# A change to a kernel

A Trainium2 kernel in raw Bass. Each change is traced through the code before it is run; then its result is given, and at the end why.

## The inputs

From the reference program:

~~~python
kernel_name = 'mk_conv_preact_d2_conv_nhwc256_f8c1e7'
~~~

The reference program's inputs, by name, type and shape:

~~~text
x: float32 [1, 128, 256, 256]
L0_conv_ln_w: float32 [128, 256, 256]
L0_conv_ln_b: float32 [128, 256, 256]
L0_conv_wq: float32 [256, 128]
L0_conv_wk: float32 [256, 128]
L0_conv_wv: float32 [256, 128]
L0_conv_wb: float32 [4, 128]
L0_conv_wg_w: float32 [256, 128]
L0_conv_wg_b: float32 [256]
L0_conv_wrep_w: float32 [128, 256]
L0_conv_wrep_b: float32 [128]
L1_conv_nonbatched_bias: float32 [1, 8, 256, 256]
L1_conv_Wq: float32 [256, 256]
L1_conv_Wk: float32 [256, 256]
L1_conv_Wv: float32 [256, 256]
L1_conv_Wg: float32 [256, 256]
L1_conv_gating_bias: float32 [256]
L1_conv_Wo: float32 [256, 256]
L1_conv_bo: float32 [256]
~~~

## The kernel

This version passes the check below. Parts that the changes do not touch are left out, as marked.

~~~python
from contextlib import ExitStack
import concourse.bass as bass
from concourse import mybir
ALU = mybir.AluOpType
ACT = mybir.ActivationFunctionType
AX = mybir.AxisListType
F32 = mybir.dt.float32
F16 = mybir.dt.float16
P = 128
BANK = 512
BIG = 3.0e38
GROUPS = 32
EPS_NORM = 1e-5
def wait(eng, sem, value):
    if isinstance(value, int) and value <= 0:
        return
    eng.wait_ge(sem, value)
def each_row(eng, rows, blk, row):
    n = rows // blk
# ... lines 20 to 29 left out
def copied(eng, S, r, h, nh):
    mine = [n for n in range(nh) if (n in BY_DVE[nh]) == (h in BY_DVE[nh])]
    wait(eng, S["ptv" if h in BY_DVE[nh] else "pt"], r * len(mine) + mine.index(h) + 1)
def two_layers(nc, x, ln_w, ln_b, wq0, wk0, wv0, wg0, wb0, wg0_b, wrep, wrep_b,
               pair_bias1, wq1, wk1, wv1, wg1, wg1_b, wo1, bo1, ident, out):
    C, H, W = x.shape
    JT = W // P
    NH0 = wb0.shape[1]
    D0 = wq0.shape[1] // NH0
    NH1 = pair_bias1.shape[0]
    D1 = wq1.shape[1] // NH1
    D = W
    MT = wq0.shape[1] // P
    GS = W // GROUPS
    COUNT = float(C * H * GS)
    SCALE0 = float(D0) ** -0.5
    SCALE1 = float(D1) ** -0.5
    QR = 4
    CH = QR * W
    NCH = H // QR
    PR = 2
    PW = PR * W
    NP = H // PR
    NR1 = C
    BW = 32
    with ExitStack() as ctx:
        def sb(name, shape, dt=F32):
            return ctx.enter_context(nc.sbuf_tensor(name, shape, dt))
        def sem(name):
            return ctx.enter_context(nc.semaphore(name))
        ps = ctx.enter_context(nc.psum_tensor("ps", [P, 8, BANK], F32))
# ... lines 61 to 66 stand in the diff
        ones = sb("ones", [P, P])
        wq0_sb, wk0_sb = (sb(n, [P, MT * P]) for n in ("wq0_sb", "wk0_sb"))
        wb0_sb = sb("wb0_sb", [P, BW])
        gb0 = sb("gb0", [P, MT])
        gb1 = sb("gb1", [P, MT])
        rb0 = sb("rb0", [P, 1])
        split0 = {n: sb(f"{n}0_parts", [P, 2, MT * P], F16) for n in "qkvg"}
        split1 = {n: sb(f"{n}1_parts", [P, 2, MT, D], F16) for n in "qkvg"}
        wrep_sb = sb("wrep_sb", [P, MT, C])
        wo1_parts = sb("wo1_parts", [P, 2, MT, D], F16)
        bo1_sb = sb("bo1_sb", [P, JT, D])
        nbias0 = sb("nbias0", [P, NH0, JT, W])
        nbias1 = sb("nbias1", [P, NH1, JT, W])
        abuf = sb("abuf", [P, 3, 2, CH])
        ya, sq = (sb(n, [P, 2, CH]) for n in ("ya", "sq"))
        prod = sb("prod", [3 * BW, 2, CH])
        sum0 = sb("sum0", [P, 2, CH])
        bias_parts = nc.dram_tensor("bias_parts", [3, NH0, H, W], F32, kind="Internal").ap()
# ... lines 85 to 88 left out
        mean_r, rstd_r = sb("mean_r", [P, PR, W]), sb("rstd_r", [P, PR, W])
        parts_sb = abuf[:].rearrange("p a n (m t k) -> p a (n m) t k", t=JT, k=W)
        x_in, w_in, b_in, xln, xres, x1 = (
            sb(n, [P, 2, PW]) for n in ("x_in", "w_in", "b_in", "xln", "xres", "x1"))
        wq1_sb, wk1_sb, wv1_sb, wg1_sb = (buf[:, n].rearrange("p (t d) -> p t d", t=MT)
                                          for buf in (w_in, b_in) for n in range(2))
        wv0_sb, wg0_sb = (xln[:, 0, n * MT * P:(n + 1) * MT * P] for n in range(2))
        wo1_sb = xln[:, 1].rearrange("p (t d) -> p t d", t=MT)
# ... lines 97 to 99 left out
        qk_sb = sb("qk_sb", [P, 2, 4, MT, W], F16)
        HH0, HH1 = P // D0, P // D1
        stacked = sb("stacked", [P, 2, HH1, 2, MT, W], F16)
        stacked1 = stacked[:]
        th_sb = sb("th_sb", [P, 2, MT, W])
        v_sb = sb("v_sb", [P, 2, JT, MT * P])
        p_sb = sb("p_sb", [P, 4, JT, W])
        pT_sb = sb("pT_sb", [P, NH1, JT, W])
        nmax = sb("nmax", [P, 2, 2 * NH1])
        rsum = sb("rsum", [P, 2, 2 * NH1])
        rinv = sb("rinv", [P, 2 * NH1])
        rwide = sb("rwide", [P, JT, MT * P])
        gr_sb = sb("gr_sb", [P, MT, W])
        og_sb = sb("og_sb", [P, MT, W])
        og_parts = sb("og_parts", [P, 2, MT, W], F16)
        late = [pT_sb[:].rearrange("p (a n h) t k -> p a n (h t k)", a=2, n=2)[:, a] for a in range(2)]
        late.append(p_sb[:].rearrange("p (n h) t k -> p n (h t k)", n=2))
        xa, wa, ba = ([abuf[:, a, 0], abuf[:, a, 1], late[a][:, 0], late[a][:, 1]] for a in range(3))
        r_in, xn, r_b, y_sb = (buf[:, n].rearrange("p (b t d) -> p b t d", b=2, t=JT)
                               for buf in (ya, sq) for n in range(2))
        xnT = sb("xnT", [P, 2, MT, W], F16)
        x1_dram = nc.dram_tensor("x1_dram", [C, H, W], F32, kind="Internal").ap()
# ... lines 122 to 135 left out
        def layer_sems(n):
            names = ("s", "t", "av", "q", "k", "v", "g", "r", "out", "max", "exp", "qh", "qe", "kh", "ke", "ve", "ge",
                     "pt", "ptv", "den", "wide", "gr", "gate", "oh", "oe", "fin", "xh", "nstep", "ln", "sstep", "res", "xt", "xte", "seen")
            return {k: sem(f"l{n}_{k}") for k in names}
        S0, S1 = layer_sems(0), layer_sems(1)
        l1_stacked = [[sem(f"l1_stacked{par}_{hh}") for hh in range(P // D1)] for par in range(2)]
        c_loaded = [sem("c_loaded0"), sem("c_loaded1")]
        c_stored = [sem("c_stored0"), sem("c_stored1")]
# ... lines 144 to 152 left out
        x1_l = x1_dram.rearrange("b (t l) d -> b l t d", t=JT)
        out_l = out.rearrange("b (t l) d -> b l t d", t=JT)
        weight_loads = [
            (ident_sb[:], ident), (wq0_sb[:], wq0), (wk0_sb[:], wk0), (wv0_sb[:], wv0), (wg0_sb[:], wg0),
            (wrep_sb[:], wrep.rearrange("(t p) o -> p t o", p=P)),
            (gb0[:], wg0_b), (gb1[:], wg1_b), (rb0[:], wrep_b),
# ... lines 159 to 164 left out
        weight_loads += [(bo1_sb[:, t, :], bo1.partition_broadcast(P)) for t in range(JT)]
        weight_loads += [(nbias1[:, h], pair_bias1[h].rearrange("(t p) k -> p t k", p=P)) for h in range(NH1)]
# ... lines 167 to 171 left out
        def _(sp):
            sp.wait_ge(consts_set, 1)
            sp.dma_start(wb0_sb[:, 0:NH0], wb0).then_inc(wb0_in, 16)
            def load_chunk(n, k):
                wait(sp, a_mm, n - 3)
                sp.sem_inc(sp_seen, 1)
                wait(sp, a_sum, n * 2 - 4)
# ... lines 179 to 181 left out
            def store_products(n, par):
                wait(sp, a_out, n + 1)
                for a in range(3):
                    sp.dma_start(parts_c[n, a], prod[a * BW:a * BW + NH0, par]).then_inc(a_stored[par], 16)
# ... lines 186 to 207 left out
            for a in range(3):
                for t in range(JT):
# ... lines 210 to 212 left out
            def load_pair(p, par):
                wait(sp, S0["res"], p - 1)
# ... lines 215 to 217 left out
            def store_pair(p, par):
                wait(sp, S0["fin"], p * 2 + 2)
                sp.dma_start(x1_p[p], x1[:, par]).then_inc(c_stored[par], 16)
            def row0(b, k, prv, cur, nxt):
                r = b * 4 + k
                if cur and k % 2 == 0 and not (isinstance(b, int) and b * 2 + k // 2 + 2 >= NP):
                    load_pair(b * 2 + k // 2 + 2, k // 2)
                if prv and cur and k % 2 == 1 and not (isinstance(b, int) and b * 2 + k // 2 < 1):
# ... lines 226 to 231 left out
            for par in range(2):
                sp.wait_ge(c_stored[par], 16 * (NP // 2))
            def load_row(r, par):
                wait(sp, S1["res"], r - 1)
                sp.dma_start(r_in[:, par], x1_l[r]).then_inc(e_loaded[par], 16)
            def store_row(r, par):
                wait(sp, S1["fin"], r + 1)
                sp.dma_start(out_l[r], y_sb[:, par]).then_inc(e_stored[par], 16)
            def row1(b, k, prv, cur, nxt):
# ... lines 241 to 243 left out
                if cur and not (isinstance(r, int) and r + 2 >= NR1):
                    load_row(r + 2, k)
                if nxt:
                    par = (k + 1) % 2
                    sp.wait_ge(S1["ke"], r + 2)
                    for hh in range(HH1):
                        for n in range(HH1):
                            q, k_ = n // 2, 2 + n % 2
                            sp.dma_start(stacked1[n * D1:(n + 1) * D1, par, hh],
                                         qk_sb[hh * D1:(hh + 1) * D1, par, q:k_ + 1:k_ - q]
                                         ).then_inc(l1_stacked[par][hh], 16)
# ... lines 255 to 261 left out
        def _(pool):
# ... lines 263 to 266 left out
            nc.gpsimd.tensor_scalar(nbias1[:], nbias1[:], -1.0, 0.0, ALU.mult, ALU.add).then_inc(setup_done, 1)
            nc.gpsimd.tensor_scalar(gb0[:], gb0[:], 0.5, 0.0, ALU.mult, ALU.add).then_inc(setup_done, 1)
            nc.gpsimd.tensor_scalar(gb1[:], gb1[:], 0.5, 0.0, ALU.mult, ALU.add).then_inc(setup_done, 1)
            nc.gpsimd.tensor_scalar(wv0_sb[:], wv0_sb[:], 0.5, 0.0, ALU.mult, ALU.add).then_inc(split_step, 1)
            nc.gpsimd.tensor_scalar(wv1_sb[:], wv1_sb[:], 0.5, 0.0, ALU.mult, ALU.add).then_inc(split_step, 1)
            pool.wait_ge(split_step, 2)
            whole = [(wq0_sb, split0["q"]), (wk0_sb, split0["k"]), (wv0_sb, split0["v"]), (wg0_sb, split0["g"]),
                     (wq1_sb, split1["q"]), (wk1_sb, split1["k"]), (wv1_sb, split1["v"]), (wg1_sb, split1["g"]),
                     (wo1_sb, wo1_parts)]
            for w, parts in whole:
                nc.gpsimd.tensor_scalar(parts[:, 0], w[:], 1.0, 0.0, ALU.mult, ALU.add).then_inc(split_step, 1)
            pool.wait_ge(split_step, 2 + len(whole))
            for w, parts in whole:
                last = nc.gpsimd.tensor_tensor(parts[:, 1], w[:], parts[:, 0], ALU.subtract)
            last.then_inc(setup_done, 1)
            mean, rstd = mean_r[:].rearrange("p r j -> p (r j)"), rstd_r[:].rearrange("p r j -> p (r j)")
            def norm_pair(i, par):
                p = i * 2 + par
                pool.wait_ge(c_loaded[par], i * 48 + 48)
                wait(pool, S0["v"], p * 2 - 2)
# ... lines 287 to 292 left out
                nc.gpsimd.tensor_tensor(xln[:, par], xln[:, par], b_in[:, par], ALU.add).then_inc(S0["nstep"], 1)
                pool.wait_ge(S0["nstep"], p * 5 + 4)
                pool.sem_inc(S0["seen"], 1)
                nc.gpsimd.tensor_scalar(xparts[:, par, 0], xln[:, par], 1.0, 0.0, ALU.mult, ALU.add
                                        ).then_inc(S0["nstep"], 1)
                pool.wait_ge(S0["nstep"], p * 5 + 5)
                nc.gpsimd.tensor_tensor(xparts[:, par, 1], xln[:, par], xparts[:, par, 0], ALU.subtract
                                        ).then_inc(S0["ln"], 1)
            def sum_pair(i, par):
                p = i * 2 + par
                wait(pool, S0["fin"], p * 2 + 2)
                wait(pool, S0["sstep"], p * 3)
                nc.gpsimd.tensor_tensor(sqr[:], x1[:, par], x1[:, par], ALU.mult).then_inc(S0["sstep"], 1)
                nc.gpsimd.tensor_tensor(sum1[:, 0], sum1[:, 0], x1[:, par], ALU.add).then_inc(S0["sstep"], 1)
                pool.wait_ge(S0["sstep"], p * 3 + 1)
                nc.gpsimd.tensor_tensor(sum1[:, 1], sum1[:, 1], sqr[:], ALU.add).then_inc(S0["sstep"], 1)
            def residual_pair(i, par):
                p = i * 2 + par
                wait(pool, S0["fin"], p * 2 - 2)
                pool.sem_inc(S0["seen"], 1)
                nc.gpsimd.tensor_scalar(xres[:, par], x_in[:, par], 1.0, rb0[:, 0:1], ALU.mult, ALU.add
                                        ).then_inc(S0["res"], 1)
# ... lines 315 to 325 left out
            mean1 = mean_r[:, 0:1, :].to_broadcast([P, JT, D])
            rstd1 = rstd_r[:, 0:1, :].to_broadcast([P, JT, D])
            def norm_row(i, par):
                r = i * 2 + par
                pool.wait_ge(e_loaded[par], i * 16 + 16)
                wait(pool, S1["xt"], r - 1)
                nc.gpsimd.tensor_tensor(xn[:, par], r_in[:, par], mean1, ALU.subtract).then_inc(S1["nstep"], 1)
                pool.wait_ge(S1["nstep"], r + 1)
                nc.gpsimd.tensor_tensor(xn[:, par], xn[:, par], rstd1, ALU.mult).then_inc(S1["ln"], 1)
            def residual_row(r, par):
                wait(pool, S1["fin"], r - 1)
                nc.gpsimd.tensor_tensor(r_b[:, par], r_in[:, par], bo1_sb[:], ALU.add).then_inc(S1["res"], 1)
            def split_outputs(r):
                wait(pool, S1["gate"], r + 1)
                pool.sem_inc(S1["seen"], 1)
                nc.gpsimd.tensor_scalar(og_parts[:, 0], og_sb[:], 1.0, 0.0, ALU.mult, ALU.add).then_inc(S1["oh"], 1)
                pool.wait_ge(S1["oh"], r + 1)
                nc.gpsimd.tensor_tensor(og_parts[:, 1], og_sb[:], og_parts[:, 0], ALU.subtract).then_inc(S1["oe"], 1)
# ... lines 344 to 362 left out
        def _(pe):
            mm = nc.tensor.matmul
            PARTS = ((0, 0), (0, 1), (1, 0))
            def products(i, k):
                n, par = i * 4 + k, k % 2
                wait(pe, a_out, n - 1)
                pe.wait_ge(a_loaded[k], i * 48 + 48)
                pe.wait_ge(a_prod, n + 1)
                for half in range(CH // BANK):
                    cols = slice(half * BANK, (half + 1) * BANK)
                    for a, src in enumerate((ya[:, par], wa[k], ba[k])):
                        last = mm(psA[par][a * BW:(a + 1) * BW, half, :], wb0_sb[:], src[:, cols],
                                  start=True, stop=True)
                last.then_inc(a_mm, 1)
            pe.wait_ge(wb0_in, 16)
            for k in range(4):
                products(0, k)
            with pe.Fori(1, NCH // 4) as i:
                for k in range(4):
                    products(i, k)
            def totals(k):
                pe.wait_ge(st_red, 2 * k + 2)
                mm(ps[:, 4, 0:2 * GROUPS], ones[:], gsum[:].rearrange("p s g -> p (s g)"),
                   start=True, stop=True).then_inc(st_mm, 1)
            pe.wait_ge(consts_set, CONSTS)
            totals(0)
            pe.wait_ge(weights_in, WEIGHTS)
# ... lines 390 to 404 stand in the diff
                g = r * NH1 + h
                m, hh = h % MT, h // MT
                if m == 0:
                    pe.wait_ge(l1_stacked[par][hh], nth * (16 * HH1))
                wait(pe, S1["exp"], g * 2 - 2)
                for t in range(JT):
# ... lines 411 to 416 stand in the diff
                for t in range(JT):
                    for u in range(JT):
                        last = nc.tensor.transpose(psT[h % 2][:, u, t * P:(t + 1) * P],
                                                   p_sb[:, h % 4, t, u * P:(u + 1) * P], ident_sb[:])
                last.then_inc(S["t"], 1)
            def weigh_values(S, r, half, nh, d, par):
                first, end = half * nh // 2, (half + 1) * nh // 2
                for n in range(first, end):
                    if not any((n in BY_DVE[nh]) == (m in BY_DVE[nh]) for m in range(n + 1, end)):
                        copied(pe, S, r, n, nh)
                if half == 0:
                    pe.wait_ge(S["ve"], r + 1)
                    wait(pe, S["gate"], r)
                for u in range(JT):
                    for h in range(first, end):
                        m, lo = h * d // P, h * d % P
                        last = mm(psO[lo:lo + d, m, :], v_sb[:, par, u, h * d:(h + 1) * d], pT_sb[:, h, u, :],
                                  start=(u == 0), stop=(u == JT - 1), skip_group_check=True)
                last.then_inc(S["av"], 1)
            def turn_sums(S, r, bank):
# ... lines 437 to 443 stand in the diff
                r = b * 4 + k
                k1 = (k + 1) % 4
                xr = [xparts[:, k1 // 2, a, (k1 % 2) * W:(k1 % 2 + 1) * W] for a in range(2)]
# ... lines 447 to 491 stand in the diff
                r = b * 2 + k
                par = (k + 1) % 2
                def project(bank, w):
                    for m in range(MT):
                        for c in range(MT):
                            for n, (a, e) in enumerate(PARTS):
                                last = mm(psJ[bank][:, m, :], w[:, a, c, m * P:(m + 1) * P], xnT[:, e, c, :],
                                          start=(c + n == 0), stop=(c == MT - 1 and n == 2))
                    return last
                for h in range(NH1):
                    if nxt and h == 0:
                        pe.wait_ge(S1["ln"], r + 2)
                        wait(pe, S1["ge"], r + 1)
                        for m in range(MT):
                            for t in range(JT):
                                last = nc.tensor.transpose(psJ[0][:, m, t * P:(t + 1) * P],
                                                           xn[:, par, t, m * P:(m + 1) * P], ident_sb[:])
                        last.then_inc(S1["xt"], 1)
                    if cur:
                        scores1(r, h, k % 2, b + 1)
                    if cur and h >= 2:
                        turn_probs(S1, r, h - 2, NH1)
                    if prv and h < 2:
                        turn_probs(S1, r - 1, h + 6, NH1)
                    if prv and h == 0:
                        weigh_values(S1, r - 1, 0, NH1, D1, (k - 1) % 2)
                    if nxt and h == 1:
                        pe.wait_ge(S1["xte"], r + 2)
                        wait(pe, S1["ve"], r + 1)
                        project(1, split1["q"]).then_inc(S1["q"], 1)
                    if nxt and h == 2:
# ... lines 523 to 529 stand in the diff
                        for t in range(JT):
                            for c in range(MT):
                                for n, (a, e) in enumerate(PARTS):
                                    last = mm(psJ[1][:, t, :], xnT[:, a, c, t * P:(t + 1) * P],
                                              split1["v"][:, e, c, :],
                                              start=(c + n == 0), stop=(c == MT - 1 and n == 2))
                        last.then_inc(S1["v"], 1)
                    if nxt and h == 5:
                        pe.wait_ge(S1["ke"], r + 2)
                        project(0, split1["g"]).then_inc(S1["g"], 1)
                    if prv and h >= 6:
                        pe.wait_ge(S1["oe"], r)
                        t = h - 6
                        for m in range(MT):
                            for n, (a, c) in enumerate(PARTS):
                                last = mm(psJ[2][:, t, :], og_parts[:, a, m, t * P:(t + 1) * P],
                                          wo1_parts[:, c, m, :],
                                          start=(m + n == 0), stop=(m == MT - 1 and n == 2))
                        if t == JT - 1:
                            last.then_inc(S1["out"], 1)
# ... lines 550 to 552 left out
        def _(act):
            def chunk(i, k):
                n, par = i * 4 + k, k % 2
                act.wait_ge(a_loaded[k], i * 48 + 48)
                wait(act, a_sum, n * 2)
                nc.scalar.activation(sq[:, par], xa[k], ACT.Square).then_inc(a_sq, 1)
                act.wait_ge(a_mm, n + 1)
                wait(act, a_stored[par], (i * 2 + k // 2) * 48)
                nc.scalar.activation(prod[:, par].rearrange("p (h n) -> p h n", n=BANK), psA[par],
                                     ACT.Copy).then_inc(a_out, 1)
            for k in range(4):
                chunk(0, k)
            with act.Fori(1, NCH // 4) as i:
                for k in range(4):
                    chunk(i, k)
            def sqrt_of(col, n, count):
                act.wait_ge(st_var, count)
                nc.scalar.activation(st[:, col, 0:n], st[:, col - 1, 0:n], ACT.Sqrt).then_inc(st_sqrt, 1)
            sqrt_of(1, GROUPS, 1)
            sqrt_of(5, 1, 2)
            act.wait_ge(setup_done, SETUP_OPS)
            def exponentials(S, r, h, nh, par):
                act.wait_ge(S["max"], r * nh + h + 1)
                for t in range(JT):
# ... lines 577 to 582 stand in the diff
            def gates(S, r, bank, par, half_bias):
# ... lines 584 to 608 stand in the diff
                r = b * 2 + k
                par = (k + 1) % 2
                for h in range(NH1):
                    if nxt and h == 0:
                        act.wait_ge(S1["xt"], r + 2)
                        nc.scalar.activation(xnT[:, 0], psJ[0], ACT.Copy).then_inc(S1["xh"], 1)
                    if nxt and h == 2:
                        for hh in range(HH1):
                            wait(act, l1_stacked[par][hh], (b + k) * (16 * HH1))
                        act.wait_ge(S1["q"], r + 2)
                        nc.scalar.activation(qk_sb[:, par, 0], psJ[1], ACT.Copy, scale=-SCALE1).then_inc(S1["qh"], 1)
                    if nxt and h == 3:
                        act.wait_ge(S1["k"], r + 2)
                        nc.scalar.activation(qk_sb[:, par, 2], psJ[0], ACT.Copy).then_inc(S1["kh"], 1)
# ... lines 623 to 629 stand in the diff
        @block.vector
        def _(dve):
            nc.vector.memset(sum0[:], 0.0).then_inc(a_sum, 2)
            def chunk(i, k):
                n, par = i * 4 + k, k % 2
                dve.wait_ge(a_loaded[k], i * 48 + 48)
                wait(dve, a_mm, n - 1)
                nc.vector.tensor_tensor(ya[:, par], xa[k], wa[k], ALU.mult).then_inc(a_prod, 1)
                dve.wait_ge(a_sum, n * 2 + 2)
                nc.vector.tensor_tensor(sum0[:, 0], sum0[:, 0], xa[k], ALU.add).then_inc(a_sum, 1)
                dve.wait_ge(a_sq, n + 1)
                nc.vector.tensor_tensor(sum0[:, 1], sum0[:, 1], sq[:, par], ALU.add).then_inc(a_sum, 1)
            for k in range(4):
                chunk(0, k)
            with dve.Fori(1, NCH // 4) as i:
# ... lines 645 to 653 left out
            def inverse_root(col, n, to):
# ... lines 655 to 658 left out
                then(v.tensor_scalar(t, t, -0.5, 1.5, ALU.mult, ALU.add))
                then(v.tensor_tensor(to, to, t, ALU.mult))
            def group_stats(sums, rows, k):
                for s in range(2):
                    v.tensor_reduce(gsum[:, s, :], sums[:, s, :].rearrange("p (r g e) -> p g r e", r=rows, e=GS),
                                    AX.XY, ALU.add).then_inc(st_red, 1)
                dve.wait_ge(st_mm, k + 1)
                then(v.tensor_scalar(st[:, 6:8, :], ps[:, 4, 0:2 * GROUPS].rearrange("p (s g) -> p s g", s=2),
# ... lines 667 to 672 left out
            v.tensor_scalar(var, st[:, 3, :], EPS_NORM, None, ALU.add).then_inc(st_var, 1)
            dve.wait_ge(st_var, 1)
            dve.wait_ge(st_sqrt, 1)
            gr = gtot[:, 0, :]
            inverse_root(0, GROUPS, gr)
            then(v.tensor_tensor(st[:, 2, :], gr, gr, ALU.mult))
            then(v.tensor_tensor(st[:, 2, :], st[:, 2, :], st[:, 3, :], ALU.mult))
            then(v.tensor_reduce(tall[:, 0:1], st[:, 2, :], AX.X, ALU.add))
            v.tensor_scalar(st[:, 4, 0:1], tall[:, 0:1], 1.0 / GROUPS, EPS_NORM, ALU.mult, ALU.add
# ... lines 682 to 688 left out
            then(v.tensor_scalar(tall[:, 2:3], tall[:, 2:3], -0.5, 1.5, ALU.mult, ALU.add))
            then(v.tensor_tensor(inverse_root_1, inverse_root_1, tall[:, 2:3], ALU.mult))
            then(v.tensor_scalar(gr, gr, inverse_root_1, None, ALU.mult))
            def spread(r):
                for dst, src in ((mean_r, mean), (rstd_r, gr)):
                    then(v.tensor_copy(dst[:, r, :].rearrange("p (g e) -> p g e", e=GS),
                                       src.unsqueeze(2).to_broadcast([P, GROUPS, GS])))
            for r in range(PR):
                spread(r)
            dve.wait_ge(parts_in, 16 * 3 * JT)
            parts = [parts_sb[:, a].rearrange("p h t k -> p (h t) k") for a in range(3)]
            wide = [P, NH0 * JT, W]
            then(v.tensor_tensor(parts[1], parts[1], mean_r[:, 0:1, :].to_broadcast(wide), ALU.mult))
            then(v.tensor_tensor(parts[0], parts[0], parts[1], ALU.subtract))
            then(v.tensor_tensor(parts[0], parts[0], rstd_r[:, 0:1, :].to_broadcast(wide), ALU.mult))
            flat = [parts_sb[:, a].rearrange("p h t k -> p (h t k)") for a in (0, 2)]
            v.scalar_tensor_tensor(out=nbias0[:].rearrange("p h t k -> p (h t k)"), in0=flat[0], scalar=-1.0,
                                   in1=flat[1], op0=ALU.mult, op1=ALU.subtract).then_inc(bias_ready, 1)
            dve.wait_ge(bias_ready, 1)
# ... lines 708 to 718 stand in the diff
                dve.wait_ge(S["exp"], (r + 1) * nh * 2)
                v.reciprocal(rinv[:, 0:nh * JT], rsum[:, par, 0:nh * JT]).then_inc(S["den"], 1)
                dve.wait_ge(S["den"], r + 1)
                v.tensor_copy(rwide[:].rearrange("p t (h e) -> p t h e", h=nh),
                              rinv[:, 0:nh * JT].rearrange("p (h t) -> p t h", t=JT).unsqueeze(3)
                              .to_broadcast([P, JT, nh, MT * P // nh])).then_inc(S["wide"], 1)
            def gates_over_sums(S, r, bank, par):
                dve.wait_ge(S["r"], r + 1)
# ... lines 727 to 741 stand in the diff
                                       scalar=scale, in1=high.rearrange("p m j -> p (m j)"),
                                       op0=ALU.mult, op1=ALU.subtract).then_inc(sem_low, 1)
# ... lines 744 to 775 stand in the diff
            v.tensor_scalar(var, st[:, 3, :], EPS_NORM, None, ALU.add).then_inc(st_var, 1)
            dve.wait_ge(st_var, 3)
            dve.wait_ge(st_sqrt, 3)
            inverse_root(0, GROUPS, gr)
            spread(0)
            v.tensor_copy(tall[:, 3:4], gr[:, 0:1]).then_inc(stats_ready[1], 1)
            def row1(b, k, prv, cur, nxt):
                r = b * 2 + k
# ... lines 784 to 792 stand in the diff
                        dve.wait_ge(S1["t"], r * NH1 + h - 1)
                        v.tensor_copy(pT_sb[:, (h - 2) % NH1], psT[h % 2]).then_inc(S1["ptv"], 1)
                    if prv and h == 1:
                        invert_sums(S1, r - 1, NH1, par)
                    if nxt and h == 2:
                        low_part(qk_sb[:, par, 1], qk_sb[:, par, 0], psJ[1], -SCALE1, S1["qh"], S1["qe"], r + 2)
# ... lines 799 to 807 stand in the diff
                        wait(dve, e_stored[par], (b - (k == 0)) * 16)
                        v.tensor_tensor(y_sb[:, par], psJ[2], r_b[:, par], ALU.add).then_inc(S1["fin"], 1)
            each_row(dve, NR1, 2, row1)
def kernel(**inputs):
    import numpy as _np
    import concourse.bacc as _bacc
    from concourse import mybir as _mybir
    from concourse.bass_utils import run_bass_kernel_spmd as _run
    def a(name):
        return _np.asarray(inputs[name])
    def pairs_first(w):
        return w.reshape(w.shape[0], 4, 2, 32).transpose(0, 2, 1, 3).reshape(w.shape)
    C, H, W = a("x").shape[1:]
    nh0 = a("L0_conv_wb").shape[0]
    hc0 = a("L0_conv_wq").shape[0]
# ... lines 823 to 841 left out
    args.append(nc.dram_tensor("out_0_dram", (C, H, W), _mybir.dt.float32, kind="ExternalOutput").ap())
    two_layers(nc, *args)
    r = _run(nc, [arrays], core_ids=[0])
    return r.results[0]["out_0_dram"].reshape(1, C, H, W)
~~~

## The check

Each version is built for the chip and then run in the instruction-level simulator with its race detector on. The run must end, and the outputs must be finite and agree with the reference within bounds. A version can fail by a data race, a semaphore race, a deadlock, NaN or inf, wrong values, a read of memory that it has not written, or a refusal by the build. The simulator fills memory that was never written with NaN and refuses most reads of bytes that still belong to an earlier tile.

## Change 1, to the kernel above

~~~diff
--- before.py
+++ after.py
@@ -61,6 +61,9 @@
         psS = [ps[:, b, :].rearrange("p (t k) -> p t k", t=JT) for b in (0, 1)]
         psT = [ps[:, b, :].rearrange("p (t j) -> p t j", t=JT) for b in (2, 3)]
         psJ = [ps[:, b, :].rearrange("p (t j) -> p t j", t=2) for b in (4, 5, 6)]
+        psS0 = [ps[:, b, :].rearrange("p (t k) -> p t k", t=JT) for b in range(4)]
+        psT0 = ps[:, 4, :].rearrange("p (t j) -> p t j", t=JT)
+        psJ0 = [ps[:, b, :].rearrange("p (t j) -> p t j", t=2) for b in (5, 6)]
         psO = ps[:, 7, :].rearrange("p (m j) -> p m j", m=2)
         psA = [ps[0:3 * BW, b:b + 2, :] for b in (0, 2)]
         ident_sb = sb("ident_sb", [P, P])
@@ -390,15 +393,12 @@
             pe.wait_ge(setup_done, SETUP_OPS)
             pe.wait_ge(bias_ready, 1)
             def scores0(r, m, par):
-                if m == 0:
-                    pe.wait_ge(S0["qe"], r + 1)
-                    pe.wait_ge(S0["ke"], r + 1)
-                wait(pe, S0["exp"], (r * NH0 + m * HH0) * 2)
+                wait(pe, S0["exp"], (r * NH0 - NH0 + m * HH0 + HH0) * 2)
                 for t in range(JT):
                     for n, (a, c) in enumerate(PARTS):
                         for hh in range(HH0):
                             rows = slice(hh * D0, (hh + 1) * D0)
-                            last = mm(psS[hh][:, t, :], qk_sb[rows, par, a, m, t * P:(t + 1) * P],
+                            last = mm(psS0[m * HH0 + hh][:, t, :], qk_sb[rows, par, a, m, t * P:(t + 1) * P],
                                       qk_sb[rows, par, 2 + c, m, :], start=(n == 0), stop=(n == 2))
                 last.then_inc(S0["s"], HH0)
             def scores1(r, h, par, nth):
@@ -411,6 +411,25 @@
                     last = mm(psS[h % 2][:, t, :], stacked1[:, par, hh, 0, m, t * P:(t + 1) * P],
                               stacked1[:, par, hh, 1, m, :], start=True, stop=True)
                 last.then_inc(S1["s"], 1)
+            def turn_probs0(r, h):
+                pe.wait_ge(S0["exp"], (r * NH0 + h) * 2 + 2)
+                wait(pe, S0["pt"], r * NH0 + h)
+                for t in range(JT):
+                    for u in range(JT):
+                        last = nc.tensor.transpose(psT0[:, u, t * P:(t + 1) * P],
+                                                   p_sb[:, h, t, u * P:(u + 1) * P], ident_sb[:])
+                last.then_inc(S0["t"], 1)
+            def weigh_values0(r, par):
+                pe.wait_ge(S0["pt"], (r + 1) * NH0)
+                pe.wait_ge(S0["ve"], r + 1)
+                wait(pe, S0["gate"], r)
+                for m in range(MT):
+                    for u in range(JT):
+                        for hh in range(HH0):
+                            h, lo = m * HH0 + hh, hh * D0
+                            last = mm(psO[lo:lo + D0, m, :], v_sb[:, par, u, h * D0:(h + 1) * D0], pT_sb[:, h, u, :],
+                                      start=(u == 0), stop=(u == JT - 1), skip_group_check=True)
+                last.then_inc(S0["av"], 1)
             def turn_probs(S, r, h, nh):
                 pe.wait_ge(S["exp"], (r * nh + h) * 2 + 2)
                 copied(pe, S, r if h >= 2 else r - 1, (h - 2) % nh, nh)
@@ -437,7 +456,7 @@
                 pe.wait_ge(S["wide"], r + 1)
                 for m in range(MT):
                     for t in range(JT):
-                        last = nc.tensor.transpose(psJ[bank][:, m, t * P:(t + 1) * P],
+                        last = nc.tensor.transpose(bank[:, m, t * P:(t + 1) * P],
                                                    rwide[:, t, m * P:(m + 1) * P], ident_sb[:])
                 last.then_inc(S["r"], 1)
             def row0(b, k, prv, cur, nxt):
@@ -447,45 +466,58 @@
                 def project(bank, w):
                     for m in range(MT):
                         for n, (a, c) in enumerate(PARTS):
-                            last = mm(psJ[bank][:, m, :], w[:, a, m * P:(m + 1) * P], xr[c],
+                            last = mm(psJ0[bank][:, m, :], w[:, a, m * P:(m + 1) * P], xr[c],
                                       start=(n == 0), stop=(n == 2))
                     return last
-                for h in range(NH0):
-                    if nxt and h == 0:
-                        if k1 % 2 == 0:
-                            pe.wait_ge(S0["ln"], (b + (k == 3)) * 2 + k1 // 2 + 1)
-                        wait(pe, S0["ge"], r + 1)
-                        project(0, split0["q"]).then_inc(S0["q"], 1)
-                        wait(pe, S0["ve"], r + 1)
-                        project(1, split0["k"]).then_inc(S0["k"], 1)
-                    if cur and h % HH0 == 0:
-                        scores0(r, h // HH0, k % 2)
-                    if cur and h >= 2:
-                        turn_probs(S0, r, h - 2, NH0)
-                    if prv and h < 2:
-                        turn_probs(S0, r - 1, h + 2, NH0)
-                    if prv and h == 1:
-                        weigh_values(S0, r - 1, 0, NH0, D0, (k - 1) % 2)
-                        wait(pe, S0["fin"], r - 1)
-                        turn_sums(S0, r - 1, 2)
-                    if prv and h == 2:
-                        weigh_values(S0, r - 1, 1, NH0, D0, (k - 1) % 2)
-                    if nxt and h == 2:
-                        pe.wait_ge(S0["qe"], r + 2)
-                        project(0, split0["g"]).then_inc(S0["g"], 1)
-                    if nxt and h == 3:
+                if cur:
+                    pe.wait_ge(S0["qe"], r + 1)
+                    pe.wait_ge(S0["ke"], r + 1)
+                    scores0(r, 0, k % 2)
+                if prv:
+                    turn_probs0(r - 1, 2)
+                if nxt:
+                    if k1 % 2 == 0:
+                        pe.wait_ge(S0["ln"], (b + (k == 3)) * 2 + k1 // 2 + 1)
+                    wait(pe, S0["ge"], r + 1)
+                    project(0, split0["q"]).then_inc(S0["q"], 1)
+                if prv:
+                    turn_probs0(r - 1, 3)
+                if nxt:
+                    wait(pe, S0["fin"], r - 1)
+                    project(1, split0["k"]).then_inc(S0["k"], 1)
+                if cur:
+                    scores0(r, 1, k % 2)
+                if prv:
+                    weigh_values0(r - 1, (k - 1) % 2)
+                    if nxt:
                         pe.wait_ge(S0["ke"], r + 2)
-                        for t in range(JT):
-                            for n, (a, c) in enumerate(PARTS):
-                                last = mm(psJ[1][:, t, :], xr[a][:, t * P:(t + 1) * P], split0["v"][:, c, :],
-                                          start=(n == 0), stop=(n == 2))
-                        last.then_inc(S0["v"], 1)
-                    if prv and h == 3:
-                        pe.wait_ge(S0["gate"], r)
-                        for m in range(MT):
-                            last = mm(psJ[2][:, 0, :], wrep_sb[:, m, :], og_sb[:, m, :],
-                                      start=(m == 0), stop=(m == MT - 1))
-                        last.then_inc(S0["out"], 1)
+                    elif cur:
+                        pe.wait_ge(S0["ve"], r + 1)
+                    wait(pe, S0["fin"], r - 1)
+                    turn_sums(S0, r - 1, psJ0[1])
+                if cur:
+                    turn_probs0(r, 0)
+                if nxt:
+                    pe.wait_ge(S0["qe"], r + 2)
+                    project(0, split0["g"]).then_inc(S0["g"], 1)
+                    pe.wait_ge(S0["ke"], r + 2)
+                    if prv:
+                        pe.wait_ge(S0["gr"], r)
+                    for t in range(JT):
+                        for n, (a, c) in enumerate(PARTS):
+                            last = mm(psJ0[1][:, t, :], xr[a][:, t * P:(t + 1) * P], split0["v"][:, c, :],
+                                      start=(n == 0), stop=(n == 2))
+                    last.then_inc(S0["v"], 1)
+                if cur:
+                    turn_probs0(r, 1)
+                if prv:
+                    pe.wait_ge(S0["gate"], r)
+                    if nxt:
+                        pe.wait_ge(S0["ve"], r + 2)
+                    for m in range(MT):
+                        last = mm(psJ0[1][:, 0, :], wrep_sb[:, m, :], og_sb[:, m, :],
+                                  start=(m == 0), stop=(m == MT - 1))
+                    last.then_inc(S0["out"], 1)
             each_row(pe, H, 4, row0)
             totals(1)
             def row1(b, k, prv, cur, nxt):
@@ -523,7 +555,7 @@
                         project(0, split1["k"]).then_inc(S1["k"], 1)
                     if prv and h == 3:
                         wait(pe, S1["fin"], r - 1)
-                        turn_sums(S1, r - 1, 2)
+                        turn_sums(S1, r - 1, psJ[2])
                         weigh_values(S1, r - 1, 1, NH1, D1, (k - 1) % 2)
                     if nxt and h == 4:
                         pe.wait_ge(S1["qe"], r + 2)
@@ -577,6 +609,17 @@
                     nc.scalar.activation(p_sb[:, h % 4, t, :], psS[h % 2][:, t, :], ACT.Exp,
                                          bias=nmax[:, par, 2 * h + t:2 * h + t + 1], scale=-1.0,
                                          accum_out=rsum[:, par, 2 * h + t:2 * h + t + 1]).then_inc(S["exp"], 1)
+            def exponentials0(r, h, par):
+                act.wait_ge(S0["max"], r * NH0 + h + 1)
+                wait(act, S0["t"], r * NH0 + h - 3)
+                for t in range(JT):
+                    nc.scalar.activation(p_sb[:, h, t, :], psS0[h][:, t, :], ACT.Exp,
+                                         bias=nmax[:, par, 2 * h + t:2 * h + t + 1], scale=-1.0,
+                                         accum_out=rsum[:, par, 2 * h + t:2 * h + t + 1]).then_inc(S0["exp"], 1)
+            def copy_turned0(r, h):
+                act.wait_ge(S0["t"], r * NH0 + h + 1)
+                wait(act, S0["av"], r)
+                nc.scalar.activation(pT_sb[:, h], psT0, ACT.Copy).then_inc(S0["pt"], 1)
             def copy_turned(S, g, h):
                 act.wait_ge(S["t"], g + 1)
                 nc.scalar.activation(pT_sb[:, h], psT[h % 2], ACT.Copy).then_inc(S["pt"], 1)
@@ -584,25 +627,35 @@
                 act.wait_ge(S["g"], r + 1)
                 wait(act, S["gr"], r - 1)
                 for m in range(MT):
-                    last = nc.scalar.activation(th_sb[:, par, m, :], psJ[bank][:, m, :], ACT.Tanh,
+                    last = nc.scalar.activation(th_sb[:, par, m, :], bank[:, m, :], ACT.Tanh,
                                                 bias=half_bias[:, m:m + 1], scale=0.5)
                 last.then_inc(S["ge"], 1)
             def row0(b, k, prv, cur, nxt):
                 r = b * 4 + k
                 par = (k + 1) % 2
-                for h in range(NH0):
-                    if nxt and h == 0:
-                        act.wait_ge(S0["q"], r + 2)
-                        wait(act, S0["s"], r * NH0)
-                        nc.scalar.activation(qk_sb[:, par, 0], psJ[0], ACT.Copy, scale=-SCALE0).then_inc(S0["qh"], 1)
-                        act.wait_ge(S0["k"], r + 2)
-                        nc.scalar.activation(qk_sb[:, par, 2], psJ[1], ACT.Copy).then_inc(S0["kh"], 1)
-                    if nxt and h == 3:
-                        gates(S0, r + 1, 0, par, gb0)
-                    if (cur and h >= 2) or (prv and h < 2):
-                        copy_turned(S0, r * NH0 + h - 2, (h - 2) % NH0)
-                    if cur:
-                        exponentials(S0, r, h, NH0, k % 2)
+                if prv:
+                    copy_turned0(r - 1, 2)
+                if cur:
+                    exponentials0(r, 0, k % 2)
+                if prv:
+                    copy_turned0(r - 1, 3)
+                if nxt:
+                    act.wait_ge(S0["q"], r + 2)
+                    wait(act, S0["s"], r * NH0)
+                    nc.scalar.activation(qk_sb[:, par, 0], psJ0[0], ACT.Copy, scale=-SCALE0).then_inc(S0["qh"], 1)
+                if cur:
+                    exponentials0(r, 1, k % 2)
+                if nxt:
+                    act.wait_ge(S0["k"], r + 2)
+                    nc.scalar.activation(qk_sb[:, par, 2], psJ0[1], ACT.Copy).then_inc(S0["kh"], 1)
+                if cur:
+                    exponentials0(r, 2, k % 2)
+                    exponentials0(r, 3, k % 2)
+                    copy_turned0(r, 0)
+                if nxt:
+                    gates(S0, r + 1, psJ0[0], par, gb0)
+                if cur:
+                    copy_turned0(r, 1)
             each_row(act, H, 4, row0)
             sqrt_of(1, GROUPS, 3)
             def row1(b, k, prv, cur, nxt):
@@ -623,7 +676,7 @@
                     if (cur and 2 <= h < 6) or (prv and h == 1):
                         copy_turned(S1, r * NH1 + h - 2, (h - 2) % NH1)
                     if nxt and h == 6:
-                        gates(S1, r + 1, 0, par, gb1)
+                        gates(S1, r + 1, psJ[0], par, gb1)
                     if cur:
                         exponentials(S1, r, h, NH1, k % 2)
             each_row(act, NR1, 2, row1)
@@ -708,11 +761,11 @@
             v.tensor_copy(tall[:, 3:4], tall[:, 1:2]).then_inc(stats_ready[0], 1)
             dve.wait_ge(setup_done, SETUP_OPS)
             dve.wait_ge(consts_set, CONSTS)
-            def bias_and_max(S, r, h, nh, par, nbias):
+            def bias_and_max(S, r, h, nh, par, nbias, bank):
                 dve.wait_ge(S["s"], r * nh + h + 1)
                 dve.sem_inc(S["seen"], 1)
                 for t in range(JT):
-                    last = v.tensor_tensor_reduce(psS[h % 2][:, t, :], psS[h % 2][:, t, :], nbias[:, h, t, :], 1.0, BIG,
+                    last = v.tensor_tensor_reduce(bank[:, t, :], bank[:, t, :], nbias[:, h, t, :], 1.0, BIG,
                                            ALU.add, ALU.min, nmax[:, par, 2 * h + t:2 * h + t + 1])
                 last.then_inc(S["max"], 1)
             def invert_sums(S, r, nh, par):
@@ -727,15 +780,16 @@
                 dve.wait_ge(S["ge"], r + 1)
                 v.scalar_tensor_tensor(out=gr_sb[:].rearrange("p m j -> p (m j)"),
                                        in0=th_sb[:, par].rearrange("p m j -> p (m j)"), scalar=1.0,
-                                       in1=psJ[bank].rearrange("p m j -> p (m j)"),
+                                       in1=bank.rearrange("p m j -> p (m j)"),
                                        op0=ALU.add, op1=ALU.mult).then_inc(S["gr"], 1)
-            def gate_outputs(S, r):
-                dve.wait_ge(S["av"], (r + 1) * 2)
+            def gate_outputs(S, r, blocks):
+                dve.wait_ge(S["av"], (r + 1) * blocks)
+                wait(dve, S["out"], r)
                 dve.wait_ge(S["gr"], r + 1)
                 v.tensor_tensor(og_sb[:], psO, gr_sb[:], ALU.mult).then_inc(S["gate"], 1)
             def copy_values(S, r, bank, par):
                 dve.wait_ge(S["v"], r + 1)
-                v.tensor_copy(v_sb[:, par], psJ[bank]).then_inc(S["ve"], 1)
+                v.tensor_copy(v_sb[:, par], bank).then_inc(S["ve"], 1)
             def low_part(dst, high, src, scale, done, sem_low, count):
                 dve.wait_ge(done, count)
                 v.scalar_tensor_tensor(out=dst.rearrange("p m j -> p (m j)"), in0=src.rearrange("p m j -> p (m j)"),
@@ -744,32 +798,35 @@
             def row0(b, k, prv, cur, nxt):
                 r = b * 4 + k
                 par = (k + 1) % 2
-                for h in range(NH0):
-                    if nxt and h == 0:
-                        low_part(qk_sb[:, par, 1], qk_sb[:, par, 0], psJ[0], -SCALE0, S0["qh"], S0["qe"], r + 2)
-                    if prv and h == 3:
-                        gate_outputs(S0, r - 1)
-                    if cur:
-                        bias_and_max(S0, r, h, NH0, k % 2, nbias0)
-                    if prv and h == 0:
-                        invert_sums(S0, r - 1, NH0, par)
-                    if nxt and h == 0:
-                        low_part(qk_sb[:, par, 3], qk_sb[:, par, 2], psJ[1], 1.0, S0["kh"], S0["ke"], r + 2)
-                    if prv and h == 2:
-                        gates_over_sums(S0, r - 1, 2, par)
-                    if nxt and h == 3:
-                        copy_values(S0, r + 1, 1, par)
-                    if prv and h == 3:
-                        kp = (k - 1) % 4
-                        pair, half = kp // 2, kp % 2
-                        dve.wait_ge(S0["out"], r)
-                        if half == 0:
-                            i = b - (k == 0)
-                            dve.wait_ge(S0["res"], i * 2 + pair + 1)
-                            wait(dve, S0["sstep"], (i * 2 + pair - 1) * 3)
-                            wait(dve, c_stored[pair], i * 16)
-                        v.tensor_tensor(x1[:, pair, half * W:(half + 1) * W], psJ[2][:, 0, :],
-                                        xres[:, pair, half * W:(half + 1) * W], ALU.add).then_inc(S0["fin"], 1)
+                if cur:
+                    for h in range(2):
+                        bias_and_max(S0, r, h, NH0, k % 2, nbias0, psS0[h])
+                if prv:
+                    invert_sums(S0, r - 1, NH0, par)
+                if nxt:
+                    low_part(qk_sb[:, par, 1], qk_sb[:, par, 0], psJ0[0], -SCALE0, S0["qh"], S0["qe"], r + 2)
+                if cur:
+                    bias_and_max(S0, r, 2, NH0, k % 2, nbias0, psS0[2])
+                if nxt:
+                    low_part(qk_sb[:, par, 3], qk_sb[:, par, 2], psJ0[1], 1.0, S0["kh"], S0["ke"], r + 2)
+                if cur:
+                    bias_and_max(S0, r, 3, NH0, k % 2, nbias0, psS0[3])
+                if prv:
+                    gates_over_sums(S0, r - 1, psJ0[1], par)
+                    gate_outputs(S0, r - 1, 1)
+                if nxt:
+                    copy_values(S0, r + 1, psJ0[1], par)
+                if prv:
+                    kp = (k - 1) % 4
+                    pair, half = kp // 2, kp % 2
+                    dve.wait_ge(S0["out"], r)
+                    if half == 0:
+                        i = b - (k == 0)
+                        dve.wait_ge(S0["res"], i * 2 + pair + 1)
+                        wait(dve, S0["sstep"], (i * 2 + pair - 1) * 3)
+                        wait(dve, c_stored[pair], i * 16)
+                    v.tensor_tensor(x1[:, pair, half * W:(half + 1) * W], psJ0[1][:, 0, :],
+                                    xres[:, pair, half * W:(half + 1) * W], ALU.add).then_inc(S0["fin"], 1)
             each_row(dve, H, 4, row0)
             dve.wait_ge(S0["sstep"], NP * 3)
             group_stats(sum1, PR, 1)
@@ -784,9 +841,9 @@
                 par = (k + 1) % 2
                 for h in range(NH1):
                     if prv and h == 4:
-                        gate_outputs(S1, r - 1)
+                        gate_outputs(S1, r - 1, 2)
                     if cur:
-                        bias_and_max(S1, r, h, NH1, k % 2, nbias1)
+                        bias_and_max(S1, r, h, NH1, k % 2, nbias1, psS[h % 2])
                     if nxt and h == 0:
                         low_part(xnT[:, 1], xnT[:, 0], psJ[0], 1.0, S1["xh"], S1["xte"], r + 2)
                     if (cur and h >= 6) or (prv and h == 0):
@@ -799,9 +856,9 @@
                     if nxt and h == 3:
                         low_part(qk_sb[:, par, 3], qk_sb[:, par, 2], psJ[0], 1.0, S1["kh"], S1["ke"], r + 2)
                     if prv and h == 3:
-                        gates_over_sums(S1, r - 1, 2, par)
+                        gates_over_sums(S1, r - 1, psJ[2], par)
                     if nxt and h == 5:
-                        copy_values(S1, r + 1, 1, par)
+                        copy_values(S1, r + 1, psJ[1], par)
                     if prv and h == 7:
                         dve.wait_ge(S1["out"], r)
                         dve.wait_ge(S1["res"], r)
~~~

### Trace

1. The diff, in order.
 - New views: `psS0` is banks 0-3, `psT0` bank 4, `psJ0` banks 5 and 6. `psO` stays in bank 7.
 - `scores0`: the `qe`/`ke` waits move to the caller, the `exp` threshold changes, and each head gets its own bank.
 - New `turn_probs0` (bank 4, `t`) and `weigh_values0` (bank 7, `av` now one per row).
 - `turn_sums`, `gates`, `gates_over_sums`, `copy_values` and `bias_and_max` take a bank view instead of an index.
 - PE `row0` is rewritten: k, the turned sums, v and the output product all share bank 6. q and g share bank 5.
 - ACT gets `exponentials0` and `copy_turned0`, and its `row0` is reordered.
 - DVE `row0` is reordered, and `gate_outputs` gains `blocks` and an `out` wait.
 - Layer 1 calls pass `psJ[0]`, `psJ[1]`, `psJ[2]` and `psS[h % 2]`.

2. Shapes. `pairs_first` and the two-wide `psO` fit MT = 2, JT = 2, W = 256. With NH0 = 4, D0 = 64 and HH0 = 2, each `[P, 2, 256]` fp32 view is 2 KiB, one bank. `h = m * HH0 + hh` runs 0..3, so `psS0[h]` and `pT_sb[:, h]` are in range. The two row tiles of `scores0` (partitions 0-63 and 64-127) go to different banks. The Trainium skill's PSUM page says different row tiles may not share a bank at once, and here they do not.

3. Do the score banks get overwritten early? For row r and m = 0 the wait is `exp >= (4r - 4 + 2) * 2`, which covers heads 0 and 1 of row r-1. For m = 1 it is `8r`, all four heads. At r = 5 these are 36 and 40. Each count follows ACT's last read of that bank, and ACT itself waited on `max`. Closed.

4. Bank 4 and `p_sb`. `turn_probs0(r, h)` waits `pt >= 4r + h`, so the preceding copy out of bank 4 has finished. `exponentials0` waits `t >= 4r + h - 3`, which is the turn of (r-1, h), so `p_sb[:, h]` is free. `copy_turned0` waits `av >= r`, so row r-1 has consumed `pT_sb`. Closed.

5. Is there a cycle in a middle row? PE issues the row's first scores, turns 2 and 3 of r-1, q, k, the second scores, values, sums, turn 0, g, v, turn 1 and out. ACT's `copy_turned0(r-1, 2)` needs only that turn. Its `kh` comes after exponentials 0 and 1. DVE's k low part comes after `bias_and_max` head 2, which needs the second scores; PE issues those before its `ke >= r + 2` wait. v waits `gr >= r`, which needs `r` from `turn_sums` and `ge`. out waits `gate` and `ve`, and DVE issues both before its own `out` wait. No cycle appears.
 In the last trip, with only prv, sums waits `fin >= H - 1`, already met by the preceding row.

6. Bank 5. q waits `ge >= r + 1`, the gates of row r and the last readers of g. g waits `qe >= r + 2`, and the low part itself waits for `qh`. Closed for all rows, the first trip included: at r = 0 the wait is `ge >= 1`.

7. Bank 6 in a middle row, r = 5. k(6) waits `fin >= 4`, so row 3's output has been read. Sums(4) waits `ke >= 7`, v(6) waits `gr >= 5`, and out(4) waits `ve >= 7`. In row 6, k(7) waits `fin >= 5`, row 4's output. Each user waits for the reader before it.

8. Bank 6 in the first trips. The body of `each_row` is left out. The counts `q >= r + 2`, with `wait` skipping values of 0 or less, fit a lead-in call r = -1 with only nxt, then r = 0 with cur and nxt. With prv at r = 0 the counts for row -1 would have no producer.
 - r = -1: PE projects q(0), k(0), g(0), then v(0) into bank 6, and `v` becomes 1. DVE then runs `copy_values(S0, 0, psJ0[1], ...)`, reading bank 6 and raising `ve` to 1.
 - r = 0: PE waits `qe >= 1` and `ke >= 1`, runs `scores0(0, 0)`, waits `ge >= 1`, projects q(1), then meets `wait(pe, S0["fin"], r - 1)`. The value is -1, so no wait is emitted. `project(1, split0["k"])` writes bank 6.
 The removed line `wait(pe, S0["ve"], r + 1)` gave `ve >= 1` exactly here.

9. Does any other wait order k(1) behind the v(0) copy? `ke >= 1` is raised by the DVE instruction before the copy. `ge >= 1` comes from ACT's gates of row 0, which wait only on `g` and a skipped `gr`. `scores0(0, 0)` has an `exp` threshold of -4, skipped. For r = 0, k1 = 1, so there is no `ln` wait. The first printed waits on `ve` are inside `weigh_values0`, from row 1, and `if prv: ... wait_ge(S0["ve"], r + 2)`, also from row 1. Nothing orders the pair.

10. Row 1 repeats it. Row 0 ends with v(1) in bank 6 and no output product, as prv is false. In row 1 the wait is `fin >= 0`, skipped again. The `exp >= 8` wait in `turn_probs0(0, 3)` reaches DVE's `bias_and_max` head 3 of row 0, which stands before `copy_values(1)`. `ge >= 2` does not involve that copy. So k(2) against the copy of v(1) is also unordered. From row 2, `fin >= 1` implies out(0), which waited `ve >= 3`, so the hole closes.

11. Remaining places. `gate_outputs` with blocks 1 and 2 matches one and two `av` increments. Its `out >= r` wait protects `og_sb`. `psJ[0]` and `psJ[1]` in layer 1 are the old banks 4 and 5. `totals(1)` into bank 4 waits on `st_red`, behind all of `fin`. These hold.

12. Forecast. The fault is the lost `ve` wait in rows 0 and 1: a TensorE write and a VectorE read of bank 6 with no semaphore chain between them. Twelve score matmuls and a projection may separate them in time, so the values might come out right, but the race detector should report the unordered pair. The same-bank overlap is also the PSUM collision that the Trainium skill's PSUM page warns of. The residual doubt is the omitted `each_row` and how much the detector depends on timing.

Verdict before the run: it fails with a data race (chance of passing: 17 in 100).

### Result

The version failed with a data race.

~~~text
PsumBankConflict: PSUM bank conflict (core 0): PE WRITE(ps) and the earlier DVE READ(ps) both use PSUM bank 6, partitions 0-31, and nothing orders them: the earlier instruction is DVE instruction #227 and engine PE is only synchronized with DVE instructions through #226.
Prior Instruction I-4651 : DVE TensorCopy wait:S[l0_v]>=1 out=[dt.float32@v_sb_set:[[1024, 128], [1, 512]]] in=[dt.float32@ps_set+3072:[[4096, 128], [1, 512]]]  update:S[l0_ve]++1
Current Instruction I-962 :  PE Matmult out=[dt.float32@ps_set+3072:[[4096, 128], [1, 256]]] in=[dt.float16@xparts_set+256:[[2048, 128], [1, 256]], dt.float16@k0_parts_set:[[512, 128], [1, 128]]] start_tensor_calc=True stop_tensor_calc=False tile_size=(128, 128) tile_position=(0, 0) 
~~~

## Trying a fix

Steps 8 and 9 found this fault. `PE WRITE(ps)` is I-962, the k(1) projection reading `k0_parts_set`; the earlier read is I-4651, `copy_values` for row 0, DVE #227, which raises `l0_ve`. Offset 3072 is bank 6. Step 10's row 1 pair needs the same `ve` wait.

~~~diff
--- before.py
+++ after.py
@@ -485,4 +485,5 @@
                 if nxt:
                     wait(pe, S0["fin"], r - 1)
+                    wait(pe, S0["ve"], r + 1)
                     project(1, split0["k"]).then_inc(S0["k"], 1)
                 if cur:
~~~

At r = 0 and r = 1 the waits become `ve >= 1` and `ve >= 2`, the copies of v(0) and v(1). Later rows keep `fin` too. No deadlock should follow: DVE's `copy_values` for row r stands in the preceding call, and everything before it needs only PE work of that call. At r = -1 the value is 0 and skipped. The remaining risk is a second race or wrong value hidden behind this early stop, including in left-out lines. Chance of passing: 88 in 100.

The patched version passed the check.

The run confirms that with the `ve` wait no race or deadlock is reported; the patched version was not run on a chip. It cures the fault. From row 2 the wait adds no order, since `fin >= 1` there already implies `ve >= 3`. It gives up only the unsafe overlap in rows 0 and 1. The forecast's "needs only PE work of that call" is false: `low_part`, `gates_over_sums` and `invert_sums` also wait on ACT, through `qh`, `kh`, `ge` and `exp`.

## Why change 1 failed

A PSUM write by one engine must be ordered against another engine's read of the same bank and 32-partition quadrant; the message and the Trainium skill's PSUM page both carry this rule. Before the change, `wait(pe, S0["ve"], r + 1)` protected the k projection, because the increment sits on the copy itself. That page reports an error status and wrong reads when such accesses overlap, so a run on a chip can give wrong results if the timing lets them meet; this was not run.

The trace in hindsight. The forecast and its cause were right; steps 8 and 9 decided it. Step 5 has one false order: "turns 2 and 3 of r-1, q, k". The code issues turn 2, q, turn 3, k; the absence of a cycle does not depend on it. Step 5 also says that `copy_turned0(r-1, 2)` needs only that turn, but it waits for `av >= r - 1` too; the PE issues that `weigh_values0` in the preceding trip, so no cycle follows. Step 1 says that `bias_and_max` takes a bank view instead of an index, but it had no bank argument before and used `psS[h % 2]`.

Steps 5 and 8 to 10, and the row counts of the try, rested on the left-out `each_row`. The copy of v(0) that precedes the failing write bears out the lead-in trip.

Step 10's second instance, k(2) against the copy of v(1), is not named by the message. The added wait covers it with `ve >= 2`, so the patched version does not have it; no run tested that instance alone. Step 12's doubt about the detector is settled for the pair in the message.

To carry over. When several products come to share one PSUM bank and a wait on the last reader is replaced by a wait on a later stage, evaluate the new count in the first trips, where that stage has not run and a count of 0 or less emits no wait.
